# A change to a kernel

A Trainium2 kernel in raw Bass. Each change is traced through the code before it is run; then its result is given, and at the end why.

## The inputs

From the reference program:

~~~python
kernel_name = 'mk_gnn_resnorm_d4_gnn_r8_d339b7'
~~~

The reference program's inputs, by name, type and shape:

~~~text
x: float32 [6250, 128]
src: int32 [106250]
dst: int32 [106250]
edge_type_4: int32 [106250]
edge_weight1: float32 [106250, 1]
node_type_3: int32 [6250]
L0_gnn_W: float32 [128, 128]
L0_gnn_W_self: float32 [128, 128]
L0_gnn_a_in: float32 [4, 64]
L0_gnn_a_out: float32 [4, 64]
L0_gnn_bias: float32 [128]
L0_gnn_ln_gamma: float32 [128]
L0_gnn_ln_beta: float32 [128]
L1_gnn_W_in: float32 [3, 128, 128]
L1_gnn_b_in: float32 [3, 128]
L1_gnn_Wk: float32 [2, 3, 128, 128]
L1_gnn_bk: float32 [2, 3, 128]
L1_gnn_Wq: float32 [2, 3, 128, 128]
L1_gnn_bq: float32 [2, 3, 128]
L1_gnn_Wv: float32 [2, 3, 128, 128]
L1_gnn_bv: float32 [2, 3, 128]
L1_gnn_Wa: float32 [2, 3, 128, 128]
L1_gnn_ba: float32 [2, 3, 128]
L1_gnn_a_rel: float32 [2, 4, 4, 32, 32]
L1_gnn_m_rel: float32 [2, 4, 4, 32, 32]
L1_gnn_mu: float32 [2, 4, 4]
L1_gnn_skip: float32 [2, 3]
L2_gnn_W: float32 [128, 128]
L2_gnn_b: float32 [128]
L3_gnn_edge_w: float32 [1, 128]
L3_gnn_edge_b: float32 [128]
L3_gnn_w1: float32 [128, 128]
L3_gnn_b1: float32 [128]
L3_gnn_w2: float32 [128, 128]
L3_gnn_b2: float32 [128]
L3_gnn_res_w: float32 [128, 128]
L3_gnn_res_b: float32 [128]
L3_gnn_eps: float32 [1]
L3_gnn_gamma: float32 [128]
L3_gnn_beta: float32 [128]
~~~

## The kernel

This version passes the check below. Parts that the changes do not touch are left out, as marked.

~~~python
from contextlib import ExitStack
import concourse.bass as bass
from concourse import mybir
P = 128
N = 6250
E = 106250
D = 128
H = 4
HD = D // H
R = 4
T = 3
NB = -(-N // P)
NP = NB * P
EC = -(-E // (P * 16)) * 16
assert P * EC >= E
CH = 8
GT = 7
# ... lines 18 to 22 left out
LB = 4
# ... lines 24 to 28 left out
SJ = 16
SN = CK // SJ
QH = 8
# ... lines 32 to 37 stand in the diff
ACT = mybir.ActivationFunctionType
AX = mybir.AxisListType
F32 = mybir.dt.float32
# ... lines 41 to 55 left out
    def sb(self, name, shape, dt=F32):
        return self.ctx.enter_context(self.nc.sbuf_tensor(f"{self.tag}_{name}", shape, dt))
    def ps(self, name, shape, dt=F32):
        return self.ctx.enter_context(self.nc.psum_tensor(f"{self.tag}_{name}", shape, dt))
    def sem(self, name):
        self.sems.append(self.nc.alloc_semaphore(f"{self.tag}_{name}"))
        return self.sems[-1]
    def block(self):
        return self.ctx.enter_context(self.nc.Block())
class Passed:
    def __init__(self, pool, sem):
        self.pool, self.sem = pool, sem
    def __call__(self):
        self.pool.sem_inc(self.sem, 1)
class Chain:
    def __init__(self, eng, sem):
        self.eng, self.sem, self.n = eng, sem, 0
# ... lines 73 to 105 left out
def cols3(ap):
    return ap.rearrange("p (a b) -> p a b", b=1)
def load_inputs(nc, g, a):
    with Space(nc, "ld") as s:
        loaded, made, chain = s.sem("loaded"), s.sem("made"), s.sem("chain")
        keys = s.sb("keys", [P, 3, EC], I32)
        weights = s.sb("weights", [P, EC])
        types = s.sb("types", [P, NB], I32)
# ... lines 114 to 131 left out
        def _(sp):
            sp.wait_ge(chain, 3)
            for k, src in ((1, a.dst), (0, a.src), (2, a.edge_type)):
                sp.dma_start(keys[0:full, k, :], src[0:full * EC].rearrange("(p c) -> p c", c=EC)).then_inc(loaded, 16)
# ... lines 136 to 141 left out
            with nc.allow_non_contiguous_dma(reason="one word a node, once"):
                sp.dma_start(types[:, 0:NB - 1], a.node_type[0:(NB - 1) * P].rearrange("(n p) -> p n", p=P)).then_inc(loaded, 16)
# ... lines 144 to 239 left out
def count_keys(nc, g, k, tag):
    with Space(nc, tag) as s:
        low, high, counted = s.sem("low"), s.sem("high"), s.sem("counted")
# ... lines 243 to 267 left out
        def _(act):
            for n in (0, 1):
                act.wait_ge(across, n + 1)
                act.activation(lows[:, n, 0:even, :].rearrange("p q w -> p (q w)"), px[:, n, 0:even * P], ACT.Copy)
                act.activation(lows[0:EC - even * P, n, even, :], px[0:EC - even * P, n, even * P:(even + 1) * P],
                               ACT.Copy).then_inc(lows_ok, 1)
        @block.vector
        def _(v):
            v.memset(zero[:, :], 0.0).then_inc(zeroed, 1)
            for c in range(NCH):
                if c >= 2:
                    v.wait_ge(counted, c - 1)
                compare(v, olo[:, c % 2, :, :], g.iota_b[:, :], digit_chunk(g, k, c, 0)).then_inc(low, 1)
# ... lines 281 to 286 left out
        def _(pe):
            pe.wait_ge(zeroed, 1)
            pe.matmul(pc[:, 0:NB], zero[:, :], zero[:, 0:NB], start=True, stop=False, skip_group_check=True)
            for c in range(NCH):
                pe.wait_ge(low, c + 1)
# ... lines 292 to 321 left out
    with nc.allow_non_contiguous_dma(reason="one word a partition, once"):
        sp.dma_start(b.prev[:, :], slots[0:P * EC, :].rearrange("(p c) w -> p c w", p=P)[:, 0, k:k + 1]).then_inc(b.loaded, 16)
def table_part(v, link, g, b, k, pb, i):
    F, t, small, diag, bc = b.F, b.t, b.small, b.diag, b.bc
    own = b.rec[:, :, k]
# ... lines 327 to 343 left out
    elif i == 5:
        v.tensor_scalar(diag[:, 0, :], g.ident[:, :], small[:, 0:1], None, ALU.mult)
        v.tensor_scalar(diag[:, 1, :], g.ident[:, :], own[:, 0:1], None, ALU.mult)
        v.tensor_scalar(diag[:, 2, :], g.ident[:, :], own[:, EC - 1:EC], None, ALU.mult).then_inc(b.ruled, 1)
# ... lines 348 to 396 left out
def place_edges(nc, g, k, slots, tag, blank=(), count=None, project=None):
    with Space(nc, tag) as s:
# ... lines 399 to 404 left out
        cleared, zeroed, waited = s.sem("cleared"), s.sem("zeroed"), s.sem("waited")
        olo = s.sb("olo", [P, 2, CH, P], BF16)
        ohi = s.sb("ohi", [P, HB, CH, NB], BF16)
        low = s.sb("low", [P, LB, CH, P], BF16)
# ... lines 409 to 431 left out
        if project is not None:
# ... lines 433 to 435 left out
            x_zero, loaded, gathered, across, typed, masks_out = (s.sem(x) for x in (
                "x_zero", "loaded", "gathered", "across", "typed", "masks_out"))
            x_turned, x_copied, made, scored, evac, packed = (s.sem(x) for x in (
                "x_turned", "x_copied", "made", "scored", "evac", "packed"))
# ... lines 440 to 446 stand in the diff
            xs = s.sb("xs", [P, 2, GT, D])
            xt = s.sb("xt", [P, 2, P])
            ht = s.sb("ht", [P, 2, P])
            row = s.sb("row", [P, 2, W0])
            first = s.sb("first", [P, H])
            p1 = s.ps("p1", [P, 512])
# ... lines 453 to 456 left out
        def _(sp):
            sp.wait_ge(zeroed, 2 if blank else 1)
            sp.dma_start(slots[0:1, :], edge[:, :]).then_inc(cleared, 16)
            n = 1
            for dst, w, whole in blank:
                step = EC * 4 // w
                body = dst[0:P * EC, :].rearrange("(p c) w -> p c w", p=P)
                for c in range(0, EC if whole else 0, step):
                    z = min(step, EC - c)
                    sp.dma_start(body[:, c:c + z, :], zrow[:, 0:z * w].rearrange("p (c w) -> p c w", w=w)).then_inc(cleared, 16)
                    n += 1
                sp.dma_start(dst[P * EC:P * EC + 1, :], zrow[0:1, 0:w]).then_inc(cleared, 16)
                n += 1
                spare = dst[P * EC + 1:dst.shape[0], :].rearrange("(n p) w -> p n w", p=P)
                for c in range(0, spare.shape[1], step):
                    z = min(step, spare.shape[1] - c)
                    sp.dma_start(spare[:, c:c + z, :], zrow[:, 0:z * w].rearrange("p (c w) -> p c w", w=w)).then_inc(cleared, 16)
                    n += 1
            if project is not None:
# ... lines 476 to 491 left out
                with nc.allow_non_contiguous_dma(reason="attention vectors into a block diagonal, once"):
                    for v_, vec in enumerate((a.a_in, a.a_out)):
                        for h in range(H):
                            for half in (0, 1):
                                col = (half * 2 + v_) * H + h
# ... lines 497 to 510 stand in the diff
                sp.wait_ge(stored[0], 16 * (NB - NB // 2))
                sp.wait_ge(stored[1], 16 * (NB // 2))
            sp.wait_ge(cleared, 16 * n)
        @block.vector
        def _(v):
# ... lines 516 to 566 left out
            def pack(n):
                b = n % 2
                v.wait_ge(scored, n + 1)
                if n >= 2:
                    v.wait_ge(stored[b], n // 2 * 16)
# ... lines 572 to 574 left out
                v.tensor_copy(row[:, b, D:D + 2 * H], p2[:, P + 2 * D:P + 2 * D + 2 * H]).then_inc(packed, 1)
# ... lines 576 to 599 left out
        def _(pe):
# ... lines 601 to 634 left out
            def turn_x(n):
# ... lines 636 to 644 left out
                pe.transpose(p1[:, 0:P], xs[:, n // GT % 2, n % GT, :], g.ident[:, :]).then_inc(x_turned, 1)
            def project_x(n):
# ... lines 647 to 649 left out
                if n >= 1:
                    pe.wait_ge(packed, n)
# ... lines 652 to 660 left out
            if project is not None:
                pe.wait_ge(gathered, 1)
                for t in range(T):
                    o = pe.transpose(p1[0:NB, t * P:(t + 1) * P], tmc[:, t, :], g.ident[:, :])
                o.then_inc(across, 1)
            for c in range(-2, NCH + 1):
# ... lines 667 to 681 left out
                if project is not None:
# ... lines 683 to 689 left out
                    if c == TAB0 + 5:
                        pe.wait_ge(b_.ruled, 1)
                        pe.wait_ge(x_copied, c // 2 + 1)
                        pe.matmul(p1[:, 0:3 * P], g.ones[:, :], b_.diag[:, :, :].rearrange("p a b -> p (a b)"),
                                  start=True, stop=True).then_inc(b_.spread, 1)
        @block.scalar
# ... lines 696 to 702 stand in the diff
                    act.wait_ge(apart, c - LB + 1)
                act.dma_start(low[:, c % LB, :, :].rearrange("p c w -> p (c w)"),
                              g.low_rows[k][c * CH:(c + 1) * CH, :].rearrange("(o c) w -> o (c w)", o=1).to_broadcast([P, CH * P])
                              ).then_inc(row_ok[c % LB], 16)
            def turned_digits(c):
# ... lines 708 to 711 left out
                act.activation(f, low[:, c % LB, :, :], ACT.Square, bias=g.minus[:, 0:1]).then_inc(apart, 1)
# ... lines 713 to 715 left out
                act.activation(otb[:, c % 2, :, :], f, ACT.Relu, bias=1.0, scale=-1.0).then_inc(low_b, 1)
                act.wait_ge(low_b, c + 1)
                act.activation(f, f, ACT.Relu, bias=1.0, scale=-1.0).then_inc(low_f, 1)
            for c in range(LB - 1):
                load_row(c)
            for c in range(-3, NCH + 1):
# ... lines 722 to 725 left out
                if project is not None and c >= 0 and c // 2 < NB:
                    n = c // 2
                    if c % 2 == 0:
# ... lines 729 to 731 left out
                        act.activation(xt[:, n % 2, :], p1[:, 0:P], ACT.Copy).then_inc(x_copied, 1)
                    else:
                        act.wait_ge(made, n + 1)
                        act.activation(ht[:, n % 2, :], p2[:, 0:P], ACT.Copy).then_inc(evac, 1)
        @block.gpsimd
        def _(pool):
# ... lines 738 to 740 left out
            for c in range(NCH):
# ... lines 742 to 747 left out
                if project is not None and c % 2 == 1 and 0 <= (c - 5) // 2 < NB:
                    n = (c - 5) // 2
                    pool.wait_ge(packed, n + 1)
# ... lines 751 to 787 left out
def attention_sweep(nc, g, k, table, width, index, score, voff, array, out, tag):
    dots = score is None
    with Space(nc, tag) as s:
# ... lines 791 to 794 left out
        stored = [s.sem(f"stored{b}") for b in (0, 1)]
        first_ok, back, waited = s.sem("first_ok"), s.sem("back"), s.sem("waited")
        G = s.sb("G", [P, GR, CK, width])
# ... lines 798 to 818 left out
        W = AW[:, cell:cell + H * CK].rearrange("p (h c) -> p h c", h=H)
        QS = s.ps("QS", [P, QH, D])
        LB = s.ps("LB", [P, 512])
        L = LB[:, 0:H * (CK + 1)].rearrange("p (h c) -> p h c", h=H)
        pr, pt, pa = (AW[:, q * 512:(q + 1) * 512] for q in range(3))
        X = s.sb("X", [P, 2, H, HD + 1, CK + 1])
# ... lines 825 to 831 left out
        def _(pool):
# ... lines 833 to 843 left out
            for b in (0, 1):
                pool.wait_ge(stored[b], 16 * SN * (NCK // 2))
# ... lines 846 to 854 left out
        def _(sp):
# ... lines 856 to 866 left out
            for c in range(NCK):
# ... lines 868 to 870 left out
                for j in range(0, CK, SJ):
                    sp.dma_start(rows_out[:, c * CK + j:c * CK + j + SJ, :], ROW[:, c % 2, j:j + SJ, :]).then_inc(stored[c % 2], 16)
            for b in (0, 1):
                sp.wait_ge(stored[b], 16 * SN * (NCK // 2))
        @block.scalar
        def _(act):
            act.wait_ge(init, 1)
            def flags(c):
                if c >= 2:
                    act.wait_ge(shifted, c - 1)
                act.activation(FL[:, c % 2, :, 1:CK + 1],
                               g.FNEG[:, k, c * CK:(c + 1) * CK].rearrange("p (o c) -> p o c", o=1).to_broadcast([P, H, CK]),
                               ACT.Copy).then_inc(flagged, 1)
            def turn_values(c):
# ... lines 885 to 887 left out
                act.activation(VT[:, c % 2, :, :], G[:, c % GR, :, voff:voff + D].rearrange("p c w -> p w c"), ACT.Copy).then_inc(turned_v, 1)
            def powers(c):
# ... lines 890 to 896 left out
                act.activation(X[:, c % 2, :, HD, 1:CK + 1], DW[:, c % 2, :, 1:CK + 1], ACT.Exp).then_inc(powered, 1)
            def rows_of(c):
                act.wait_ge(summed, c + 1)
                if c >= 2:
                    act.wait_ge(stored[c % 2], 16 * SN * (c // 2))
                act.activation(ROW[:, c % 2, :, D + H:RO], M[:, c % 2, :, 1:CK + 1].rearrange("p h c -> p c h"), ACT.Copy)
                act.activation(ROW[:, c % 2, :, 0:D + H], X[:, c % 2, :, :, 1:CK + 1].rearrange("p h d c -> p c (h d)"),
                               ACT.Copy).then_inc(rowed, 1)
# ... lines 905 to 918 left out
        def _(v):
# ... lines 920 to 932 left out
            v.sem_inc(init, 1)
# ... lines 934 to 971 left out
            def fall(c):
                b = c % 2
                v.tensor_tensor(Z[:, b, :, 1:CK + 1], M[:, b, :, 0:CK], M[:, b, :, 1:CK + 1], ALU.subtract).then_inc(z_ok, 1)
# ... lines 975 to 1065 left out
            v.tensor_tensor(E[:, :, :], E[:, :, :], cols3(mc[:, 0, :]).to_broadcast([P, H, P]), ALU.subtract).then_inc(shrunk, 1)
# ... lines 1067 to 1085 left out
def plain_sweep(nc, g, a, table, weight, out, tag):
    w = D + 1 if weight else D
    k = 1
    with Space(nc, tag) as s:
# ... lines 1090 to 1092 left out
        stored = [s.sem(f"stored{b}") for b in (0, 1)]
        first_ok, back, waited = s.sem("first_ok"), s.sem("back"), s.sem("waited")
        G = s.sb("G", [P, GR, CK, D])
# ... lines 1096 to 1098 left out
        S = s.ps("S", [P, 2, CK, D])
# ... lines 1100 to 1108 left out
        def _(pool):
# ... lines 1110 to 1118 left out
            for b in (0, 1):
                pool.wait_ge(stored[b], 16 * SN * (NCK // 2))
# ... lines 1121 to 1129 left out
        def _(sp):
# ... lines 1131 to 1136 left out
            for c in range(NCK):
                sp.wait_ge(rowed, c + 1)
                for j in range(0, CK, SJ):
                    sp.dma_start(rows_out[:, c * CK + j:c * CK + j + SJ, :], ROW[:, c % 2, j:j + SJ, :]).then_inc(stored[c % 2], 16)
            for b in (0, 1):
                sp.wait_ge(stored[b], 16 * SN * (NCK // 2))
        @block.scalar
        def _(act):
            if weight:
                act.wait_ge(chain, 2)
            for c in range(NCK):
# ... lines 1148 to 1150 left out
                act.activation(ROW[:, c % 2, 0:CK - 1, 0:D], S[:, c % 2, 0:CK - 1, :], ACT.Copy).then_inc(rowed, 1)
        @block.vector
        def _(v):
# ... lines 1154 to 1157 left out
            def beside(c):
# ... lines 1159 to 1166 left out
                if 0 <= G < NB // GT:
                    cut = slice(G * GT, (G + 1) * GT)
                    wide = [P, GT, D]
                    line = vec[:, :].rearrange("p (o d) -> p o d", o=1).to_broadcast(wide)
# ... lines 1171 to 1174 left out
                    else:
                        own = g.OWN[:, cut, :]
                        link(v.tensor_tensor(own, own, cols3(g.DINV[:, cut]).to_broadcast(wide), ALU.mult))
                        link(v.tensor_tensor(own, own, line, ALU.add))
            for c in range(NCK):
# ... lines 1180 to 1182 left out
                if c >= 2:
                    v.wait_ge(rowed, c - 1)
                    v.wait_ge(stored[b], 16 * SN * (c // 2))
# ... lines 1186 to 1195 left out
                v.sem_inc(used, 1)
# ... lines 1197 to 1207 left out
class Wide:
# ... lines 1209 to 1213 left out
    def run(self, loads, body, stores=()):
        s = self.s
        block = s.block()
        stored = s.sem("stored")
# ... lines 1218 to 1233 left out
        def _(act):
# ... lines 1235 to 1237 left out
            if stores:
                act.wait_ge(self.chain, count["n"])
                for dst, src in stores:
                    act.dma_start(dst, src).then_inc(stored, 16)
                act.wait_ge(stored, 16 * len(stores))
def norm_rows(v, link, fn, buf, sq, st):
# ... lines 1244 to 1246 left out
    link(v.tensor_tensor(buf, buf, cols3(st[:, 0, :]).to_broadcast(full), ALU.add))
# ... lines 1248 to 1252 left out
    link(v.tensor_tensor(buf, buf, cols3(st[:, 2, :]).to_broadcast(full), ALU.mult))
def row_of(ap):
    return ap.rearrange("(o d) -> o d", o=1).to_broadcast([P, D])
def by_tile(row):
    return row.rearrange("p (o d) -> p o d", o=1).to_broadcast([P, NB, D])
def attention_mean(v, link, NV, eps, rec, dst):
    cell = NV[:, :, 0:D + H].rearrange("p n (h d) -> p n h d", h=H)
    link(v.tensor_scalar(rec, cell[:, :, :, HD], eps, None, ALU.add))
    link(v.reciprocal(rec, rec))
    for h in range(H):
        last = v.tensor_tensor(dst[:, :, h * HD:(h + 1) * HD], cell[:, :, h, 0:HD],
                               rec[:, :, h:h + 1].to_broadcast([P, NB, HD]), ALU.mult)
# ... lines 1265 to 1273 left out
def turn_layer(nc, g, a, sums, closes_l0, l, tables, tag):
    gcn = tables is None
    LAG = 11 if gcn else 3
    NG = NB // GT
    RING = 4 if gcn else NG
    with Space(nc, tag) as s:
        fetched = [s.sem(f"fetched{q}") for q in range(NG)]
        masks_ok = [s.sem(f"masks_ok{q}") for q in range(NG)]
        types_ok = [s.sem(f"types_ok{b}") for b in (0, 1)]
        w_ok, par_ok, rel_ok, cleared, scaled, chain, meaned, centered, squared, ready, rooted, ask, ans, normed = (
            s.sem(x) for x in ("w_ok", "par_ok", "rel_ok", "cleared", "scaled", "chain", "meaned", "centered", "squared", "ready",
                               "rooted", "ask", "ans", "normed"))
        turned_x, masked_x, made_h, h_kept, kept = (s.sem(x) for x in ("turned_x", "masked_x", "made_h", "h_kept", "kept"))
        NV = s.sb("NV", [P, RING * GT, RO])
# ... lines 1288 to 1297 stand in the diff
        if closes_l0:
            par = s.sb("par", [P, 3, D])
        else:
            AG = s.sb("AG", [P, 2, GT, D])
            sk = s.sb("sk", [P, T])
            gate = s.sb("gate", [P, 2, NB])
        if gcn:
# ... lines 1305 to 1309 left out
            pg = s.ps("pg", [P, 512])
            centered2, squared2, spread2, rooted2, normed2, turned2, copied2, made2, owned = (s.sem(x) for x in (
# ... lines 1312 to 1320 stand in the diff
            row = s.sb("row", [P, 2, R, 2 * D])
            first = s.sb("first", [P, D])
            pT = s.ps("pT", [P, 512])
            pq = s.ps("pq", [P, 512])
            pk = s.ps("pk", [P, 4, 512])
            turned_h, masked_h, made_kvq, kv_kept, q_kept, related, packed_k, packed_v = (s.sem(x) for x in (
                "turned_h", "masked_h", "made_kvq", "kv_kept", "q_kept", "related", "packed_k", "packed_v"))
            put = [s.sem(f"put{r}") for r in range(4)]
            taken, back = s.sem("taken"), s.sem("back")
        stored = [s.sem(f"stored{b}") for b in (0, 1)]
        waited = s.sem("waited")
        block = s.block()
        wide = [P, GT, D]
        def group(G):
            return slice(G * GT, (G + 1) * GT)
        @block.gpsimd
        def _(pool):
            passed = Passed(pool, waited)
            for n in range(NB):
# ... lines 1340 to 1342 left out
                pool.indirect_dma_start(out=NV[:, n % (RING * GT), :], out_offset=None, in_=sums,
                                        in_offset=bass.IndirectOffsetOnAxis(ap=g.LASTI[:, 0 if closes_l0 else 1, n:n + 1], axis=0)
                                        ).then_inc(fetched[n // GT], 16)
            if not gcn:
                for n in range(NB):
                    pool.wait_ge(q_kept, n + 1)
# ... lines 1349 to 1363 left out
        def _(sp):
            def masks(G):
                cut = slice(G * GT * P, (G + 1) * GT * P)
                sp.dma_start(MR[:, :, cut], g.masks_b[:, cut].rearrange("(o t) n -> o t n", o=1).to_broadcast([P, T, GT * P])
                             ).then_inc(masks_ok[G], 16)
                if not closes_l0:
                    sp.dma_start(g.HH[:, group(G), :], rows(g.kept_h)[:, group(G), :]).then_inc(masks_ok[G], 16)
                if gcn:
                    sp.dma_start(g.X[:, group(G), :], rows(g.kept_x)[:, group(G), :]).then_inc(masks_ok[G], 16)
                if closes_l0:
                    if G < NG - 1:
                        sp.dma_start(g.X[:, group(G), :], rows_of(a.x, G * GT, GT)).then_inc(masks_ok[G], 16)
                    else:
                        sp.wait_ge(cleared, 1)
                        sp.dma_start(g.X[:, G * GT:NB - 1, :], rows_of(a.x, G * GT, GT - 1)).then_inc(masks_ok[G], 16)
                        sp.dma_start(g.X[0:N - (NB - 1) * P, NB - 1, :], a.x[(NB - 1) * P:N, :]).then_inc(masks_ok[G], 16)
# ... lines 1380 to 1386 stand in the diff
                sp.dma_start(par[:, 2, :], row_of(a.ln_beta)).then_inc(par_ok, 16)
                W, B = a.W_in, a.b_in
            else:
# ... lines 1390 to 1409 stand in the diff
                masks(G)
            for s_ in range(-3, NB + LAG):
                if s_ >= 0 and s_ % GT == 0 and 2 <= s_ // GT + 1 < NG:
                    types(s_ // GT + 1)
                G = (s_ + 3) // GT
                if closes_l0 and (s_ + 3) % GT == 0 and G < NG:
# ... lines 1416 to 1418 left out
                if not gcn and (s_ - 5) % GT == 0 and 0 <= G < NG:
                    sp.wait_ge(h_kept, (G + 1) * GT)
                    sp.dma_start(rows(g.kept_h)[:, group(G), :], g.HH[:, group(G), :]).then_inc(kept, 16)
                n = s_ - 2
                if not gcn and 0 <= n < NB:
                    sp.wait_ge(packed_k, n + 1)
                    sp.wait_ge(packed_v, n + 1)
                    sp.dma_start(g.table1[n * P:(n + 1) * P, :, :].rearrange("p r w -> p (r w)"),
                                 row[:, n % 2, :, :].rearrange("p r w -> p (r w)")).then_inc(stored[n % 2], 16)
                n = s_ - 11
                if gcn and 0 <= n < NB and n % GT == GT - 1:
                    sp.wait_ge(owned, n + 1)
                    sp.dma_start(rows(g.table2)[:, group(n // GT), :], g.OWN[:, group(n // GT), :]).then_inc(stored[0], 16)
            if gcn:
                sp.wait_ge(stored[0], 16 * NG)
            else:
                if not closes_l0:
# ... lines 1436 to 1438 left out
                sp.wait_ge(stored[0], 16 * (NB - NB // 2))
                sp.wait_ge(stored[1], 16 * (NB // 2))
# ... lines 1441 to 1450 stand in the diff
                v.sem_inc(ask, 1)
                v.wait_ge(ans, 1)
# ... lines 1453 to 1455 left out
                for t in range(1, T):
# ... lines 1457 to 1459 left out
            if gcn:
                link(v.tensor_scalar(g.DINV[:, :], g.CNT[:, 1, :], 1.0, None, ALU.add))
                v.sem_inc(ask, 1)
                v.wait_ge(ans, 2)
                link(v.reciprocal(g.DINV[:, :], g.DINV[:, :]))
            def mean(G, eps, dst):
# ... lines 1466 to 1468 left out
                link(v.tensor_scalar(rec[:, :, :], cell[:, :, :, HD], eps, None, ALU.add))
                link(v.reciprocal(rec[:, :, :], rec[:, :, :]))
                v.tensor_tensor(dst.rearrange("p n (h d) -> p n h d", h=H), cell[:, :, :, 0:HD],
                                rec[:, :, :].rearrange("p n (h o) -> p n h o", o=1).to_broadcast([P, GT, H, HD]),
                                ALU.mult).then_inc(meaned, 1)
                v.wait_ge(meaned, G + 1)
            def close_part(G, j):
# ... lines 1476 to 1487 left out
                elif j == 2:
                    v.tensor_tensor(hh, hh, cols3(st[:, 0, :]).to_broadcast(wide), ALU.add).then_inc(centered, 1)
# ... lines 1490 to 1493 left out
                elif j == 4:
                    v.wait_ge(rooted, 2 * G + 1)
                    link(v.reciprocal(st[:, 2, :], st[:, 2, :]))
                    link(v.tensor_tensor(hh, hh, cols3(st[:, 2, :]).to_broadcast(wide), ALU.mult))
                    link(v.tensor_tensor(hh, hh, flat(par[:, 1, :]), ALU.mult))
                    link(v.tensor_tensor(x, x, hh, ALU.add))
                elif j == 5:
                    link(v.tensor_reduce(st[:, 0, :], x, AX.X, ALU.add))
                    link(v.tensor_scalar(st[:, 0, :], st[:, 0, :], -1.0 / D, None, ALU.mult))
                    v.tensor_tensor(x, x, cols3(st[:, 0, :]).to_broadcast(wide), ALU.add).then_inc(centered, 1)
                else:
# ... lines 1505 to 1509 left out
                    v.tensor_tensor(x, x, cols3(st[:, 2, :]).to_broadcast(wide), ALU.mult).then_inc(normed, 1)
                    v.wait_ge(normed, G + 1)
            def gelu_part(G, j):
# ... lines 1513 to 1531 left out
                elif j == 5:
                    v.wait_ge(masks_ok[G], 48 if gcn else 32)
                    hh = g.HH[:, group(G), :]
                    link(v.tensor_tensor(hh, hh, cols3(gate[:, 1, group(G)]).to_broadcast(wide), ALU.mult))
            def front(q):
                if q < NB:
                    if closes_l0:
# ... lines 1539 to 1541 left out
            def mask_x(n):
                v.wait_ge(turned_x, n + 1)
                if n >= 2:
                    v.wait_ge(made_h, n - 1)
                v.tensor_tensor(xm[:, n % 2, :, :], px[:, 0:P].rearrange("p (o n) -> p o n", o=1).to_broadcast([P, T, P]),
                                MR[:, :, n * P:(n + 1) * P], ALU.mult).then_inc(masked_x, 1)
            def keep_h(n):
                v.wait_ge(made_h, n + 1)
                if closes_l0:
                    v.tensor_copy(g.HH[:, n, :], ph[:, 0:D]).then_inc(h_kept, 1)
                else:
                    v.scalar_tensor_tensor(out=g.HH[:, n, :], in0=ph[:, 0:D], scalar=gate[:, 0, n:n + 1], in1=g.HH[:, n, :],
                                           op0=ALU.mult, op1=ALU.add).then_inc(h_kept, 1)
            def mask_h(n):
                v.wait_ge(turned_h, n + 1)
                if n >= 2:
                    v.wait_ge(made_kvq, n - 1)
                v.tensor_tensor(xh[:, n % 2, :, :], pT[:, 0:P].rearrange("p (o n) -> p o n", o=1).to_broadcast([P, T, P]),
# ... lines 1560 to 1569 stand in the diff
                    v.wait_ge(h_kept, (G + 1) * GT)
                    link(v.tensor_tensor(x, x, g.HH[:, group(G), :], ALU.add))
                    link(v.tensor_reduce(s2[:, 0, :], x, AX.X, ALU.add))
                    link(v.tensor_scalar(s2[:, 0, :], s2[:, 0, :], -1.0 / D, None, ALU.mult))
                    v.tensor_tensor(x, x, cols3(s2[:, 0, :]).to_broadcast(wide), ALU.add).then_inc(centered2, 1)
# ... lines 1575 to 1578 left out
                elif j == 2:
                    v.wait_ge(rooted2, G + 1)
                    link(v.reciprocal(s2[:, 2, :], s2[:, 2, :]))
                    v.tensor_tensor(x, x, cols3(s2[:, 2, :]).to_broadcast(wide), ALU.mult).then_inc(normed2, 1)
# ... lines 1583 to 1585 left out
                v.tensor_scalar(g.OWN[:, n, :], pg[:, 0:D], g.DINV[:, n:n + 1], None, ALU.mult).then_inc(owned, 1)
            for q in range(GT):
                front(q)
# ... lines 1589 to 1596 stand in the diff
                if 0 <= s_ + 2 < NB:
                    keep_h(s_ + 2)
                if not gcn:
                    if 0 <= s_ + 1 < NB:
                        mask_h(s_ + 1)
                    if 0 <= s_ - 2 < NB:
                        pack_keys(s_ - 2)
                else:
                    if 0 <= s_ - 10 < NB:
                        own_rows(s_ - 10)
                    if 0 <= s_ - 5 < NB:
                        norm_part((s_ - 5) // GT, (s_ - 5) % GT)
                front(s_ + 3 + GT)
        @block.scalar
        def _(act):
            if not closes_l0:
                act.wait_ge(ask, 1)
                act.activation(sk[:, :], sk[:, :], ACT.Exp).then_inc(ans, 1)
            if gcn:
# ... lines 1616 to 1622 left out
            def front(q):
# ... lines 1624 to 1626 left out
                if closes_l0:
# ... lines 1628 to 1641 left out
                    elif j == 1:
                        act.wait_ge(ready, G + 1)
                        act.activation(SQ[:, G % 2, :, :], SQ[:, G % 2, :, :], ACT.Exp).then_inc(rooted, 1)
# ... lines 1645 to 1661 stand in the diff
                if n >= 2:
                    act.wait_ge(made2, n - 1)
                act.activation(xt[:, n % 2, :], pf[:, 0:P], ACT.Copy).then_inc(copied2, 1)
            def norm_part(G, j):
# ... lines 1666 to 1672 left out
                front(q)
            for s_ in range(-3, NB + LAG):
                if not gcn:
                    if 0 <= s_ < NB:
                        keep_kvq(s_)
                    if 0 <= s_ - 2 < NB:
                        pack_values(s_ - 2)
                else:
                    if 0 <= s_ - 8 < NB:
                        copy_x(s_ - 8)
                    if 0 <= s_ - 5 < NB:
                        norm_part((s_ - 5) // GT, (s_ - 5) % GT)
# ... lines 1685 to 1691 stand in the diff
                    pe.wait_ge(normed, G + 1)
                if n >= 1:
                    pe.wait_ge(masked_x, n)
                src = g.X[:, n, :] if closes_l0 else AG[:, G % 2, n % GT, :]
                pe.transpose(px[:, 0:P], src, g.ident[:, :]).then_inc(turned_x, 1)
# ... lines 1697 to 1709 stand in the diff
                    pe.wait_ge(masked_h, n)
                pe.transpose(pT[:, 0:P], g.HH[:, n, :], g.ident[:, :]).then_inc(turned_h, 1)
            def make_kvq(n):
                G, q = n // GT, (n % GT) * P
                types = MT[:, G % 2, q:q + P]
                pe.wait_ge(masked_h, n + 1)
                if n >= 1:
                    pe.wait_ge(kv_kept, n)
                    pe.wait_ge(q_kept, n)
                for m in (0, 1):
# ... lines 1720 to 1739 stand in the diff
                if n >= 1:
                    pe.wait_ge(copied2, n)
# ... lines 1742 to 1747 left out
            for s_ in range(-3, NB + LAG):
# ... lines 1749 to 1752 left out
                if not gcn:
                    if 0 <= s_ + 1 < NB:
                        turn_h(s_ + 1)
                    if s_ == 0:
                        pe.wait_ge(rel_ok, 16 * 15)
                        pe.wait_ge(scaled, 1)
# ... lines 1759 to 1762 left out
                else:
                    if s_ == 8:
                        pe.wait_ge(rel_ok, 16)
# ... lines 1766 to 1769 left out
def turn_plain(nc, g, a, sums, table, NV, tag):
    NG = NB // GT
    with Space(nc, tag) as s:
# ... lines 1773 to 1775 left out
        turned, copied, made, kept, stored = (s.sem(x) for x in ("turned", "copied", "made", "kept", "stored"))
# ... lines 1777 to 1794 left out
        def _(sp):
# ... lines 1796 to 1798 left out
            for G in range(NG):
                sp.wait_ge(normed, G + 1)
                sp.dma_start(rows(table)[:, group(G), :], g.X[:, group(G), :]).then_inc(stored, 16)
            sp.wait_ge(stored, 16 * NG)
        @block.vector
        def _(v):
            link = Chain(v, chain)
            def first(G):
# ... lines 1807 to 1815 left out
                v.tensor_tensor(x, x, cols3(m[:, 0, :]).to_broadcast(wide), ALU.add).then_inc(centered, 1)
            def second(G):
# ... lines 1818 to 1823 left out
                v.tensor_tensor(x, x, cols3(m[:, 2, :]).to_broadcast(wide), ALU.mult).then_inc(normed, 1)
# ... lines 1825 to 1832 left out
        def _(act):
            def copy(n):
# ... lines 1835 to 1837 left out
                act.activation(xt[:, n % 2, :], pt[:, n % 2, 0:P], ACT.Copy).then_inc(copied, 1)
            def keep(n):
                act.wait_ge(made, n + 1)
                act.activation(g.RES[:, n, :], pb[:, n % 2, 0:D], ACT.Copy).then_inc(kept, 1)
# ... lines 1842 to 1878 left out
def close_all(nc, g, a, sums, NV, out, tag):
    NG = NB // GT
    with Space(nc, tag) as s:
# ... lines 1882 to 1884 left out
        parted, squared, varied, ready, rooted, centered, squared2, spread, rooted2, normed, stored = (s.sem(x) for x in (
# ... lines 1886 to 1891 left out
        b1 = s.sb("b1", [P, 1])
# ... lines 1893 to 1920 left out
        def _(sp):
# ... lines 1922 to 1925 left out
            for G in range(NG):
                sp.wait_ge(normed, G + 1)
                if G < NG - 1:
                    sp.dma_start(rows_of(out, G * GT, GT), g.X[:, group(G), :]).then_inc(stored, 16)
                else:
                    sp.dma_start(rows_of(out, G * GT, GT - 1), g.X[:, G * GT:NB - 1, :]).then_inc(stored, 16)
                    sp.dma_start(out[(NB - 1) * P:N, :], g.X[0:N - (NB - 1) * P, NB - 1, :]).then_inc(stored, 16)
            sp.wait_ge(stored, 16 * (NG + 1))
        @block.vector
        def _(v):
# ... lines 1936 to 1964 left out
            for G in range(NG):
                v.tensor_tensor(HH[:, group(G), :], HH[:, group(G), :], flat(stat[:, 0, :]), ALU.subtract).then_inc(parted, 1)
# ... lines 1967 to 1971 left out
            def first(G):
# ... lines 1973 to 1980 left out
                v.tensor_tensor(x, x, cols3(m[:, 0, :]).to_broadcast(wide), ALU.add).then_inc(centered, 1)
            def second(G):
# ... lines 1983 to 1988 left out
                v.tensor_tensor(x, x, cols3(m[:, 2, :]).to_broadcast(wide), ALU.mult).then_inc(normed, 1)
# ... lines 1990 to 1995 left out
        def _(act):
            act.wait_ge(loaded, 96)
            for s_ in range(-3, NB):
                n = s_ + 3
                if n < NB:
# ... lines 2001 to 2003 left out
                    act.activation(xt[:, n % 2, :], pt[:, n % 2, 0:P], ACT.Copy).then_inc(copied, 1)
                n = s_ + 2
                if 0 <= n < NB:
# ... lines 2007 to 2009 left out
                    act.activation(zt[:, n % 2, :], pz[:, n % 2, 0:P], ACT.Relu, bias=b1[:, 0:1]).then_inc(bent, 1)
# ... lines 2011 to 2074 left out
def gnn_kernel(nc, a, out):
    g = Args()
    with ExitStack() as ctx:
        def sb(name, shape, dt=F32):
            return ctx.enter_context(nc.sbuf_tensor(name, shape, dt))
        def dram(name, shape, dt=F32):
            return nc.dram_tensor(name, shape, dt, kind="Internal").ap()
# ... lines 2082 to 2086 left out
        g.TM = sb("TM", [P, NB, T])
# ... lines 2088 to 2102 left out
        PAD = P * EC + 1 + NP
        slots = [dram(f"slots{k}", (1 + P * EC, RW)) for k in (0, 1)]
        starts = [dram(f"starts{k}", (PAD, H)) for k in (0, 1)]
        queries = g.queries = dram("queries", (PAD, D))
        sums0 = dram("sums0", (P * EC + 1 + P, RO))
        sums2 = dram("sums2", (P * EC + 1 + P, D))
# ... lines 2109 to 2115 stand in the diff
        table2 = g.table2 = dram("table2", (NP, D))
        table3 = dram("table3", (NP, D))
        with nc.sbuf_tensor("HH0", [P, NB, D], F32) as g.HH:
            with nc.sbuf_tensor("NS", [P, NB, 2 * H], F32) as g.NS:
                with ExitStack() as sort:
# ... lines 2121 to 2128 left out
                    g.head = sbs("head", [P, 1])
                    g.idle = sbs("idle", [P, 1])
                    g.START = sbs("START", [P, 2, NB])
                    with ExitStack() as inputs:
# ... lines 2133 to 2135 left out
                        g.low_rows = [dram(f"low_rows{k}", (EC, P), BF16) for k in (0, 1)]
# ... lines 2137 to 2162 left out
        g.X = sb("X", [P, NB, D])
# ... lines 2164 to 2203 left out
~~~

## The check

Each version is built for the chip and then run in the instruction-level simulator with its race detector on. The run must end, and the outputs must be finite and agree with the reference within bounds. A version can fail by a data race, a semaphore race, a deadlock, NaN or inf, wrong values, a read of memory that it has not written, or a refusal by the build. The simulator fills memory that was never written with NaN and refuses most reads of bytes that still belong to an earlier tile. The race detector takes semaphore waits and drains, with what follows from them, as order. Queue order serves between TensorE's matmuls and transposes, except in the row-tile case below; on another engine it does not order a compute instruction's write after an earlier compute instruction's read, whatever the distance. It also counts as data races, when nothing orders them, two engines on one PSUM bank and 32-partition quadrant, reads included; two matmuls from different row tiles of one tiling mode into one bank and quadrant; and two Pool instructions in which different Q7 cores both read or both write the same 16 partitions, the cores being counted from each operand's start partition. A wait on an engine's compute instruction covers its earlier compute instructions. Most reads of SBUF or PSUM bytes last written under another tensor's name are refused, padding included.

## Change 1, to the kernel above

~~~diff
--- before.py
+++ after.py
@@ -32,6 +32,7 @@
 QB = 3
 BIG = 1.0e30
 RW = 4
+PART = 32
 W0 = D + 2 * H
 RO = H * (HD + 1) + H
 ALU = mybir.AluOpType
@@ -440,7 +441,6 @@
             stored = [s.sem(f"stored{b}") for b in (0, 1)]
             put, taken, back = s.sem("put"), s.sem("taken"), s.sem("back")
             tmc = s.sb("tmc", [P, T, NB])
-            tf = s.sb("tf", [NB, T, P])
             tb = s.sb("tb", [NB, T, P], BF16)
             W = s.sb("W", [P, 2, D])
             A = s.sb("A", [P, 4 * H])
@@ -497,14 +497,13 @@
                                 sp.dma_start(A[h * HD:(h + 1) * HD, col:col + 1],
                                              vec[h:h + 1, half * HD:(half + 1) * HD].rearrange("o d -> d o")).then_inc(loaded, 16)
                 sp.wait_ge(typed, 1)
-                sp.dma_start(g.masks_f.rearrange("t (n p) -> n t p", p=P), tf[:, :, :]).then_inc(masks_out, 16)
                 sp.dma_start(g.masks_b.rearrange("t (n p) -> n t p", p=P), tb[:, :, :]).then_inc(masks_out, 16)
                 for n_ in range(NB):
                     if n_ % GT == 0 and n_ + GT < NB:
                         tiles(n_ // GT + 1)
                     sp.wait_ge(packed, n_ + 1)
                     sp.dma_start(table[n_ * P:(n_ + 1) * P, :], row[:, n_ % 2, :]).then_inc(stored[n_ % 2], 16)
-                sp.wait_ge(masks_out, 32)
+                sp.wait_ge(masks_out, 16)
                 sp.wait_ge(b_.loaded, 32)
                 sp.wait_ge(x_ok[0], 16 * (NB // GT // 2 + 2))
                 sp.wait_ge(x_ok[1], 16 * (NB // GT // 2))
@@ -696,7 +695,6 @@
         def _(act):
             if project is not None:
                 act.wait_ge(across, 1)
-                act.activation(tf[:, :, :].rearrange("p t n -> p (t n)"), p1[0:NB, 0:T * P], ACT.Copy)
                 act.activation(tb[:, :, :].rearrange("p t n -> p (t n)"), p1[0:NB, 0:T * P], ACT.Copy).then_inc(typed, 1)
             def load_row(c):
                 if c >= LB:
@@ -1288,10 +1286,13 @@
         rec = s.sb("rec", [P, GT, H])
         SQ = s.sb("SQ", [P, 2, GT, D])
         MR = s.sb("MR", [P, T, NP], BF16)
-        MT = s.sb("MT", [T, 2, GT * P])
+        MT = s.sb("MT", [PART * 3, 2, GT * P], BF16)
         st = s.sb("st", [P, 3, GT])
         w1 = s.sb("w1", [P, T, D])
-        b1 = s.sb("b1", [T, D])
+        lines = 1 if gcn else 4
+        bias = s.sb("bias", [PART * 3, lines, D])
+        bp = s.sb("bp", [PART * 3, lines, D], BF16)
+        bias_ok, bias_set = s.sem("bias_ok"), s.sem("bias_set")
         xm = s.sb("xm", [P, 2, T, P])
         px = s.ps("px", [P, 512])
         ph = s.ps("ph", [P, 512])
@@ -1312,9 +1313,8 @@
                 "centered2", "squared2", "spread2", "rooted2", "normed2", "turned2", "copied2", "made2", "owned"))
         else:
             w3 = s.sb("w3", [P, 3, T, D])
-            b3 = s.sb("b3", [T, 3, D])
-            bd = s.sb("bd", [P, 2, R, D])
-            mu = s.sb("mu", [P, R * H])
+            bd = s.sb("bd", [P, 2, R, HD])
+            mu = s.sb("mu", [P, R])
             xh = s.sb("xh", [P, 2, T, P])
             kv = s.sb("kv", [P, 2, 2, P])
             qr = s.sb("qr", [P, 4, D])
@@ -1380,7 +1380,9 @@
             def types(G):
                 if G >= 2:
                     sp.wait_ge(made_h if gcn else made_kvq, (G - 1) * GT)
-                sp.dma_start(MT[:, G % 2, :], g.masks_f[:, G * GT * P:(G + 1) * GT * P]).then_inc(types_ok[G % 2], 16)
+                for i in range(3):
+                    sp.dma_start(MT[i * PART:i * PART + T, G % 2, :], g.masks_b[:, G * GT * P:(G + 1) * GT * P]
+                                 ).then_inc(types_ok[G % 2], 16)
             if closes_l0:
                 sp.dma_start(par[:, 0, :], row_of(a.bias)).then_inc(par_ok, 16)
                 sp.dma_start(par[:, 1, :], row_of(a.ln_gamma)).then_inc(par_ok, 16)
@@ -1390,20 +1392,24 @@
                 sp.dma_start(sk[:, :], a.skip[l].rearrange("(o t) -> o t", o=1).to_broadcast([P, T])).then_inc(par_ok, 16)
                 W, B = a.Wa[l], a.ba[l]
             sp.dma_start(w1[:, :, :], W.rearrange("t i o -> i t o")).then_inc(w_ok, 16)
-            sp.dma_start(b1[:, :], B).then_inc(w_ok, 16)
+            sp.wait_ge(cleared, 1)
+            for i in range(3):
+                for m, line in enumerate((B,) if gcn else (B, a.bk[tables], a.bv[tables], a.bq[tables])):
+                    sp.dma_start(bias[i * PART:i * PART + T, m, :], line).then_inc(bias_ok, 16)
             masks(0)
             types(0)
             if gcn:
                 sp.dma_start(W2[:, :], a.W2).then_inc(rel_ok, 16)
             else:
-                for m, (Wm, Bm) in enumerate(((a.Wk, a.bk), (a.Wv, a.bv), (a.Wq, a.bq))):
+                for m, Wm in enumerate((a.Wk, a.Wv, a.Wq)):
                     sp.dma_start(w3[:, m, :, :], Wm[tables].rearrange("t i o -> i t o")).then_inc(rel_ok, 16)
-                    sp.dma_start(b3[:, m, :], Bm[tables]).then_inc(rel_ok, 16)
-                sp.dma_start(mu[:, :], a.mu[tables].rearrange("(o r) h -> o (r h)", o=1).to_broadcast([P, R * H])).then_inc(rel_ok, 16)
-                sp.wait_ge(cleared, 1)
+                with nc.allow_non_contiguous_dma(reason="a word for each head and relation, once"):
+                    for h in range(H):
+                        sp.dma_start(mu[h * HD:(h + 1) * HD, :],
+                                     a.mu[tables][:, h:h + 1].rearrange("r o -> o r").to_broadcast([HD, R])).then_inc(rel_ok, 16)
                 for m, rel in enumerate((a.a_rel, a.m_rel)):
                     for h in range(H):
-                        sp.dma_start(bd[h * HD:(h + 1) * HD, m, :, h * HD:(h + 1) * HD],
+                        sp.dma_start(bd[h * HD:(h + 1) * HD, m, :, :],
                                      rel[tables, :, h].rearrange("r d e -> d r e")).then_inc(rel_ok, 16)
             types(1)
             for G in range(1, NG):
@@ -1441,10 +1447,18 @@
         @block.vector
         def _(v):
             link = Chain(v, chain)
-            if not gcn:
-                if closes_l0:
-                    v.memset(g.X[:, NB - 1, :], 0.0)
-                v.memset(bd[:, :, :, :], 0.0).then_inc(cleared, 1)
+            if closes_l0:
+                v.memset(g.X[:, NB - 1, :], 0.0)
+            v.memset(MT[:, :, :], 0.0)
+            v.memset(bias[:, :, :], 0.0).then_inc(cleared, 1)
+            v.wait_ge(bias_ok, 48 * lines)
+            link(v.tensor_copy(bp[:, :, :], bias[:, :, :]))
+            for part in (1, 2):
+                for q in range(part, 3):
+                    low = slice(q * PART, (q + 1) * PART)
+                    link(v.tensor_tensor(bias[low, :, :], bias[low, :, :], bp[low, :, :], ALU.subtract))
+                    link(v.tensor_copy(bp[low, :, :], bias[low, :, :]))
+            v.sem_inc(bias_set, 1)
             v.wait_ge(par_ok, 48 if closes_l0 else 16)
             if not closes_l0:
                 link(v.tensor_scalar(sk[:, :], sk[:, :], -1.0, None, ALU.mult))
@@ -1560,10 +1574,11 @@
                                 MR[:, :, n * P:(n + 1) * P], ALU.mult).then_inc(masked_h, 1)
             def pack_keys(n):
                 b = n % 2
-                v.wait_ge(related, n + 1)
+                v.wait_ge(related, 2 * H * (n + 1))
                 if n >= 2:
                     v.wait_ge(stored[b], 16 * (n // 2))
-                v.tensor_copy(row[:, b, :, 0:D], pk[:, 2 * b, :].rearrange("p (r w) -> p r w", r=R)).then_inc(packed_k, 1)
+                v.tensor_copy(row[:, b, :, 0:D].rearrange("p r (h e) -> p r h e", h=H),
+                              pk[:, :, 0:P].rearrange("p h (r e) -> p r h e", r=R)).then_inc(packed_k, 1)
             def norm_part(G, j):
                 x = g.X[:, group(G), :]
                 if j == 0:
@@ -1589,8 +1604,7 @@
             if not gcn:
                 v.wait_ge(rel_ok, 16 * 15)
                 link(v.tensor_scalar(mu[:, :], mu[:, :], float(HD) ** -0.5, None, ALU.mult))
-                keys = bd[:, 0, :, :].rearrange("p r (h e) -> p (r h) e", h=H)
-                v.tensor_tensor(keys, keys, cols3(mu[:, :]).to_broadcast([P, R * H, HD]), ALU.mult).then_inc(scaled, 1)
+                v.tensor_tensor(bd[:, 0, :, :], bd[:, 0, :, :], cols3(mu[:, :]).to_broadcast([P, R, HD]), ALU.mult).then_inc(scaled, 1)
             for s_ in range(-3, NB + LAG):
                 if s_ + 3 < NB:
                     mask_x(s_ + 3)
@@ -1645,17 +1659,18 @@
             def keep_kvq(n):
                 act.wait_ge(made_kvq, n + 1)
                 if n >= 2:
-                    act.wait_ge(related, n - 1)
+                    act.wait_ge(related, 2 * H * (n - 1))
                 act.activation(kv[:, n % 2, :, :].rearrange("p m n -> p (m n)"), pq[:, 0:2 * P], ACT.Copy).then_inc(kv_kept, 1)
                 if n >= 4:
                     act.wait_ge(put[n % 4], 16 * (n // 4))
                 act.activation(qr[:, n % 4, :], pq[:, 2 * P:2 * P + D], ACT.Copy).then_inc(q_kept, 1)
             def pack_values(n):
                 b = n % 2
-                act.wait_ge(related, n + 1)
+                act.wait_ge(related, 2 * H * (n + 1))
                 if n >= 2:
                     act.wait_ge(stored[b], 16 * (n // 2))
-                act.activation(row[:, b, :, D:2 * D], pk[:, 2 * b + 1, :].rearrange("p (r w) -> p r w", r=R),
+                act.activation(row[:, b, :, D:2 * D].rearrange("p r (h e) -> p r h e", h=H),
+                               pk[:, :, P:2 * P].rearrange("p h (r e) -> p r h e", r=R),
                                ACT.Copy).then_inc(packed_v, 1)
             def copy_x(n):
                 act.wait_ge(turned2, n + 1)
@@ -1685,7 +1700,8 @@
                 front(s_ + 3 + GT)
         @block.tensor
         def _(pe):
-            pe.wait_ge(w_ok, 32)
+            pe.wait_ge(w_ok, 16)
+            pe.wait_ge(bias_set, 1)
             def turn_x(n):
                 G = n // GT
                 if n % GT == 0:
@@ -1697,13 +1713,13 @@
             def make_h(n):
                 G, q = n // GT, (n % GT) * P
                 if n % GT == 0:
-                    pe.wait_ge(types_ok[G % 2], 16 * (G // 2 + 1))
+                    pe.wait_ge(types_ok[G % 2], 48 * (G // 2 + 1))
                 pe.wait_ge(masked_x, n + 1)
                 if n >= 1:
                     pe.wait_ge(h_kept, n)
                 for t in range(T):
                     pe.matmul(ph[:, 0:D], xm[:, n % 2, t, :], w1[:, t, :], start=(t == 0), stop=False)
-                pe.matmul(ph[:, 0:D], MT[:, G % 2, q:q + P], b1[:, :], start=False, stop=True).then_inc(made_h, 1)
+                pe.matmul(ph[:, 0:D], MT[:, G % 2, q:q + P], bp[:, 0, :], start=False, stop=True).then_inc(made_h, 1)
             def turn_h(n):
                 pe.wait_ge(h_kept, n + 1)
                 if n >= 1:
@@ -1720,20 +1736,23 @@
                     o = pq[:, m * P:(m + 1) * P]
                     for t in range(T):
                         pe.matmul(o, w3[:, m, t, :], xh[:, n % 2, t, :], start=(t == 0), stop=False)
-                    pe.matmul(o, b3[:, m, :], types, start=False, stop=True)
+                    pe.matmul(o, bp[:, 1 + m, :], types, start=False, stop=True)
                 o = pq[:, 2 * P:2 * P + D]
                 for t in range(T):
                     pe.matmul(o, xh[:, n % 2, t, :], w3[:, 2, t, :], start=(t == 0), stop=False)
-                pe.matmul(o, types, b3[:, 2, :], start=False, stop=True).then_inc(made_kvq, 1)
+                pe.matmul(o, types, bp[:, 3, :], start=False, stop=True).then_inc(made_kvq, 1)
             def relate(n):
                 b = n % 2
                 pe.wait_ge(kv_kept, n + 1)
-                if n >= 2:
-                    pe.wait_ge(packed_k, n - 1)
-                    pe.wait_ge(packed_v, n - 1)
-                pe.matmul(pk[:, 2 * b, :], kv[:, b, 0, :], bd[:, 0, :, :].rearrange("p r d -> p (r d)"), start=True, stop=True)
-                pe.matmul(pk[:, 2 * b + 1, :], kv[:, b, 1, :], bd[:, 1, :, :].rearrange("p r d -> p (r d)"),
-                          start=True, stop=True).then_inc(related, 1)
+                if n >= 1:
+                    pe.wait_ge(packed_k, n)
+                    pe.wait_ge(packed_v, n)
+                for m in (0, 1):
+                    for h in range(H):
+                        own = slice(h * HD, (h + 1) * HD)
+                        o = pe.matmul(pk[:, h, m * P:(m + 1) * P], kv[own, b, m, :],
+                                      bd[own, m, :, :].rearrange("p r e -> p (r e)"), start=True, stop=True)
+                        o.then_inc(related, 1)
             def turn_next(n):
                 if n % GT == 0:
                     pe.wait_ge(normed2, n // GT + 1)
@@ -2109,7 +2128,6 @@
         sums3 = dram("sums3", (P * EC + 1 + P, D + 1))
         g.kept_x = dram("kept_x", (NP, D))
         g.kept_h = dram("kept_h", (NP, D))
-        g.masks_f = dram("masks_f", (T, NP))
         g.masks_b = dram("masks_b", (T, NP), BF16)
         table0 = dram("table0", (NP, W0))
         table1 = g.table1 = dram("table1", (NP, R, 2 * D))
~~~

### Trace

1. Hunks in order.
- `PART = 32` is added.
- `place_edges`: `tf` goes, with its store to `masks_f` and its ACT copy; `masks_out` is awaited at 16.
- `turn_layer` tensors: `MT` becomes bf16 [96, 2, 896]; `b1` goes; `bias` and `bp` [96, lines, D] arrive, with semaphores `bias_ok` and `bias_set`.
- `b3` goes; `bd` is [P,2,R,32]; `mu` is [P,R].
- SP: `types` issues three DMAs; bias loads follow `cleared`; `mu` and `bd` load per head.
- DVE prologue: memsets of `MT` and `bias`, then a split of the bias into three bf16 parts.
- `pack_keys`, `keep_kvq`, `pack_values`: new `related` counts and `pk` views.
- PE: new opening waits, `types_ok` at 48, bias matmuls on `bp`, and `relate` as eight 32-row matmuls.
- The `masks_f` DRAM tensor goes.

2. Masks in `place_edges`. Does anything still count the removed DMA or copy? `masks_out` has one DMA left and the wait is 16. ACT still waits `across`, and the `tb` activation carries `.then_inc(typed, 1)`, which SP awaits before storing. `masks_f` had one remaining reader, `types`, which now reads `masks_b`, a tensor already stored in full. Masks of 0 and 1 are exact in bf16. This closes.

3. `MT` zeroes. A matmul over 96 partitions needs rows 3–31 and so on to be written. `v.memset(MT[:, :, :], 0.0)` precedes `v.memset(bias...).then_inc(cleared, 1)`; a wait on the second covers the first. SP has `sp.wait_ge(cleared, 1)` before the bias loads and before `types(0)`, so the DMAs land after the memsets. Rows 0–2, 32–34 and 64–66 then hold the masks. Both `MT` halves are memset, so `types(1)` is covered too.

4. Semaphore counts for these loads. `bias_ok`: 3 × lines DMAs, 48 × lines, as DVE awaits. `types_ok[G % 2]`: three DMAs of 16 per group; PE waits 48 for G = 0, 1 and 96 for G = 2, 3. `types(2)` waits for `made_kvq` (or `made_h`) at GT, after group 0's readers, and group 0's 48 was awaited before those matmuls, so increments of two groups do not mix. `w_ok` now has one DMA and its wait is 16.

5. `rel_ok`: weights 3, `mu` 4, `bd` 2 × 4 = 8, in all 15. The waits `16 * 15` on DVE and PE agree. For gcn the one `W2` load keeps 16. With the full [32, R, 32] block written per head, `bd` has no unwritten byte, so losing its memset is harmless. `mu` row h*32+d holds `mu[r,h]` for all r, and the product broadcasts over the 32 outputs; the scaling of head h's key rows is right.

6. Bias arithmetic. First `bp` = bf16(bias) everywhere. part 1: q = 1 and q = 2 subtract and re-round. part 2: q = 2 subtracts its second part and re-rounds. So rows 0–2, 32–34 and 64–66 hold high, middle and low parts, and the contraction adds them to about fp32 accuracy. Each slice starts at one quadrant in both inputs, and every step goes through `link`. `v.sem_inc(bias_set, 1)` follows a linked step, and PE waits for it. Mixing a bf16 matmul into an fp32 accumulation group is per-instruction: both operands `MT` and `bp` are bf16. For gcn, `lines` is 1 and only `bp[:, 0, :]` is used.

7. `relate` on PE. Head h reads partitions 32h to 32h+31 of both `kv` and `bd`, hence row tile h. Output `pk[:, h, m*128:(m+1)*128]`: one h slice is 512 fp32, 2 KiB, one bank. Do different row tiles meet in a bank? Row tile h writes only bank h, for m = 0 and m = 1. The start of m = 1 clears written bits, not data, and nothing accumulates afterwards. Safe on that count.

8. `related` counts. Each of eight matmuls adds 1, so tile n ends at 8(n+1) = `2 * H * (n + 1)`. `keep_kvq(n)` awaits 8(n−1), which is tile n−2, the earlier user of `kv[:, n % 2]`. Correct for n = 2 (8) and for the last tile, n = 48 (376).

9. The packed readers. Previously keys sat in `pk[:, 2 * b, :]` and values in `pk[:, 2 * b + 1, :]`, two banks. Now DVE's `pack_keys(n)` reads `pk[:, :, 0:P]`: columns 0–127 of all four banks, 128 partitions. ACT's `pack_values(n)` reads `pk[:, :, P:2 * P]`: columns 128–255 of the same four banks and the same quadrants. Column disjointness does not help: the Trainium skill's PSUM page states that two engines in one bank and quadrant collide, reads against reads included, wherever the columns lie.

10. Is there an order between those two reads? For n = 0 both wait only on `related` at 8; from n = 2 each also waits on `stored[b]`. Neither waits on `packed_k` or `packed_v` of the same tile. Indirectly: both run in step s_ = n+2. ACT first does `keep_kvq(n+2)`, which awaits `made_kvq`; `make_kvq(n+2)` awaits `masked_h` n+3 from `mask_h(n+2)`, run on DVE one step before `pack_keys(n)`. So that chain does not reach past `pack_keys(n)`. In the other direction, before `pack_keys(n)` DVE runs `mask_h(n+3)`, which awaits `turned_h` n+4 and `made_kvq` n+2; nothing there comes after `pack_values(n)`. SP's store waits on both but orders only what follows. So at tile 0 DVE and ACT may read banks 0–3 together.

11. Reuse of `pk` by the next tile. `relate(n)` for n ≥ 1 awaits `packed_k` and `packed_v` at n, so PE does not overwrite tile n−1 early. Could this tighter wait deadlock? `relate(n+1)` needs `pack_values(n)`, which follows `keep_kvq(n+2)`, which needs `make_kvq(n+2)`. That is met when `make_kvq(s_)` precedes `relate(s_ - 1)` in a step. The calls themselves are in omitted lines, so no deadlock is claimed. Under such an order `make_kvq(n+2)` precedes `relate(n+1)`, so the wait adds no order between the two packs either.

12. Layout of the result: `row[...]` as p r (h e) from `pk` as p h (r e) to p r h e agrees with the matmul's (r e) columns. Values would be right but for the collision.

13. Weighing. Bias splitting, zero rows and counts all close. The fault met first is the pair of unordered PSUM reads at tile 0 of the first non-gcn `turn_layer`: DVE and ACT each touch all four `pk` banks after the same `related` value with nothing between them. The forecast is a data race by PSUM bank sharing; a hang from the single-buffered `pk` is a remote second.

Verdict before the run: it fails with a data race (chance of passing: 4 in 100).

### Result

The version failed with a data race.

~~~text
PsumBankConflict: PSUM bank conflict (core 0): Activation READ(t0_pk) and the earlier DVE READ(t0_pk) both use PSUM bank 4, partitions 0-31, and nothing orders them: the earlier instruction is DVE instruction #3878 and engine Activation is only synchronized with DVE instructions through #3870.
Prior Instruction I-35213 : DVE TensorCopy wait:S[t0_related]>=8 out=[dt.float32@t0_row_set:[[2048, 128], [256, 4], [1, 128]]] in=[dt.float32@t0_pk_set:[[2048, 128], [32, 4], [512, 4], [1, 32]]]  update:S[t0_packed_k]++1
Current Instruction I-35978 : ACT Activation wait:S[t0_related]>=8 out=[dt.float32@t0_row_set+128:[[2048, 128], [256, 4], [1, 128]]] in=[dt.float32@t0_pk_set+128:[[2048, 128], [32, 4], [512, 4], [1, 32]], 0, 1, 0] func=ActivationFunctionType.Copy  update:S[t0_packed_v]++1
~~~

## Trying a fix

Steps 9 and 10 found this. DVE #3878 is `pack_keys(0)`, with `S[t0_related]>=8`; Activation is `pack_values(0)`, with the same wait. Bank 4 is the first they share, and Activation is synchronized with DVE only through #3870. The repair tried here orders the two reads.

~~~diff
--- before.py
+++ after.py
@@ -1668,4 +1668,5 @@
                 b = n % 2
                 act.wait_ge(related, 2 * H * (n + 1))
+                act.wait_ge(packed_k, n + 1)
                 if n >= 2:
                     act.wait_ge(stored[b], 16 * (n // 2))
~~~

`packed_k` reaches n + 1 when DVE's read of tile n completes, so Activation's read follows it; `relate(n + 1)` already waits for both. A cycle would need `pack_keys(n)` to depend on `pack_values(n)`. Its `mask_h(n + 3)` needs `made_kvq` only at n + 2, while `turn_h(n + 3)` likely precedes `relate(n + 1)` on PE. The left-out calls and a fault hidden behind the first remain the risk. Chance of passing: 86 in 100.

The patched version passed the check.

The pass confirms that one wait, `act.wait_ge(packed_k, n + 1)`, orders the pair on every tile and deadlocks nowhere; the patched version was not run on a chip. It cures the fault and gives up the overlap of the two copies of a tile. Making `pack_keys` wait for `packed_v` is another place, not tried. The forecast's place for `relate(n + 1)` guessed at left-out calls, and said likely.

## Why change 1 failed

The deciding rule is the check's: two engines with no order between them on one PSUM bank and 32-partition quadrant are a data race, reads included. The Trainium skill's PSUM page states the same of the chip. Before the change, keys used bank `2 * b` of `pk` and values bank `2 * b + 1`, so the two readers of a tile never met.

A chip is exposed too: the skill page measured ScalarE-read with VectorE-read raising the error on 20/20 executes when the streams overlapped, disjoint columns included, mostly with wrong data. This kernel on a chip: not run.

The trace in hindsight. The forecast before the run was right. Steps 9 and 10 decided it. The banks 0–3 of step 10 are slices counted within `pk`; the message gives the core's own number.

Recounted: `rel_ok` 3 + 4 + 8 = 15, `bias_ok` 48 × lines, `types_ok` 48 then 96, and 376 for tile 48, all as the trace has them.

Step 11 rested on left-out lines for the order of `make_kvq` and `relate`, and said so. The patched version keeps the single-buffered `pk` with its waits on `packed_k` and `packed_v`, and it ends, so the doubt about a hang is settled there. The bias split, zero rows and masks pass unchanged as well.

To carry over. When a change re-lays a PSUM tile so that parts once in separate banks share one, list every engine that reads or writes each bank and find what orders them; disjoint columns and read-only access do not excuse an unordered pair in one quadrant.
